# A change to a kernel

A Trainium2 kernel in raw Bass. Each change is traced through the code before it is run; then its result is given, and at the end why.

## The inputs

From the reference program:

~~~python
kernel_name = 'mk_seq_preln_d1_jaxref_r8_afb540'
_drawn_inputs = setup_inputs
def setup_inputs(seed: int=0):
    np.random.seed(seed)
    _w = jnp.asarray
    def _L0_attn_setup():
        import jax, jax.numpy as jnp
        import numpy as np
        DIM = 128
        HEADS = 16
        HEAD_DIM = 64
        key = jax.random.key(seed)
        ks = jax.random.split(key, 6)
        inner = HEADS * HEAD_DIM
        s = 0.02
        return {'x': jax.random.normal(ks[0], (2, 256, DIM), dtype=jnp.float32), 'Wq': jax.random.normal(ks[1], (DIM, inner), dtype=jnp.float32) * s, 'Wk': jax.random.normal(ks[2], (DIM, inner), dtype=jnp.float32) * s, 'Wv': jax.random.normal(ks[3], (DIM, inner), dtype=jnp.float32) * s, 'Wo': jax.random.normal(ks[4], (inner, DIM), dtype=jnp.float32) * s, 'bo': jax.random.normal(ks[5], (DIM,), dtype=jnp.float32) * s}
    _L0_attn_in = _L0_attn_setup()
    def _L0_ffn_setup():
        import jax, jax.numpy as jnp
        import numpy as np
        B, S, D_IN, D_OUT = (16, 512, 128, 128)
        ACT_BITS = 8
        QB = float(2 ** (ACT_BITS - 1) - 1)
        key = jax.random.key(seed)
        k1, k2, k3 = jax.random.split(key, 3)
        x = jax.random.normal(k1, (B, S, D_IN), dtype=jnp.float32)
        ternary_weight = jax.random.randint(k2, (D_OUT, D_IN), 0, 3, dtype=jnp.int32)
        bias = jax.random.normal(k3, (D_OUT,), dtype=jnp.float32)
        act_scale = (jnp.max(jnp.abs(x)) / QB).astype(jnp.float32)
        return {'x': x, 'ternary_weight': ternary_weight, 'bias': bias, 'act_scale': act_scale}
    _L0_ffn_in = _L0_ffn_setup()
    _d = {'L0_attn_x': _L0_attn_in['x'], 'L0_attn_Wq': _L0_attn_in['Wq'], 'L0_attn_Wk': _L0_attn_in['Wk'], 'L0_attn_Wv': _L0_attn_in['Wv'], 'L0_attn_Wo': _L0_attn_in['Wo'], 'L0_attn_bo': _L0_attn_in['bo'], 'L0_ffn_ternary_weight': _L0_ffn_in['ternary_weight'], 'L0_ffn_bias': _L0_ffn_in['bias'], 'L0_ffn_act_scale': _L0_ffn_in['act_scale']}
    _x0 = _d['L0_attn_x']
    _d['L0_attn_x'] = jax.random.normal(jax.random.fold_in(jax.random.key(seed), 1), (1, 2048, 128), dtype=_x0.dtype)
    del _x0
    return _d
def setup_inputs(seed=0):
    import zlib
    import numpy as np
    out = dict(_drawn_inputs(seed))
    spreads = {}
    factors = {'L0_attn_Wq': 8.0,
     'L0_attn_Wk': 8.0,
     'L0_attn_Wv': 4.546,
     'L0_attn_Wo': 4.562,
     'L0_attn_bo': 3.103}
    for name, (base, spread) in spreads.items():
        noise = np.random.default_rng([zlib.crc32(name.encode()), seed]).standard_normal(out[name].shape)
        drawn = base * np.exp(spread * noise) if base else spread * noise
        out[name] = jnp.asarray(drawn.astype(out[name].dtype))
    for name, factor in factors.items():
        out[name] = (out[name] * factor).astype(out[name].dtype)
    return out
~~~

## The kernel

This version passes the check below. Parts that the changes do not touch are left out, as marked.

~~~python
from contextlib import ExitStack
import numpy as np
import concourse.bass as bass
from concourse import mybir
F32 = mybir.dt.float32
F32R = mybir.dt.float32r
I32 = mybir.dt.int32
ALU = mybir.AluOpType
ACT = mybir.ActivationFunctionType
AX = mybir.AxisListType
P = 128
SEQ, DIM = 2048, 128
HEADS, HEAD = 16, 64
PAIRS = HEADS // 2
BLOCK = 512
BLOCKS = SEQ // BLOCK
TILES = SEQ // P
PER_BLOCK = BLOCK // P
UNITS = sum(PER_BLOCK * (b + 1) for b in range(BLOCKS))
# ... lines 20 to 22 left out
FIRST = 8
START_ITEMS = 54
THIRD_ITEM = (9, 11, 13, 17, 35, 37)
SPLIT = 31
# ... lines 27 to 38 left out
UNIT0 = [UNIT.index((b, 0)) for b in range(BLOCKS)]
ITEM_END = [max(k for k, it in enumerate(ITEM) if it[0] == b) + 1 for b in range(BLOCKS)]
FIRST_EVENTS = {
    1: ("v", 0, 6), 2: ("sum", -1, 3), 4: ("out", -1, 3), 5: ("v", 0, 7), 6: ("sum", 0, 0), 8: ("shift", 0, 2),
    9: ("k", 1, 0), 10: ("v", 1, 0), 11: ("q", 1, 0), 12: ("out", 0, 0), 13: ("k", 1, 1), 14: ("sum", 0, 1),
    16: ("v", 1, 1), 17: ("q", 1, 1), 18: ("out", 0, 1), 19: ("k", 1, 2), 20: ("v", 1, 2), 21: ("shift", 0, 3),
    22: ("v", 1, 3), 23: ("k", 1, 3), 24: ("v", 1, 4), 25: ("q", 1, 2), 26: ("sum", 0, 2), 28: ("v", 1, 5),
    29: ("q", 1, 3), 30: ("out", 0, 2), 31: ("shift", 1, 0), 32: ("shift", 1, 1),
}
EVENTS = {
    1: ("v", 0, 6), 2: ("sum", -1, 3), 4: ("out", -1, 3), 5: ("k", 1, 0), 6: ("sum", 0, 0), 8: ("shift", 0, 2),
    9: ("k", 1, 1), 10: ("v", 0, 7), 11: ("q", 1, 0), 12: ("out", 0, 0), 13: ("q", 1, 1), 14: ("sum", 0, 1),
    16: ("v", 1, 0), 17: ("k", 1, 2), 18: ("out", 0, 1), 19: ("shift", 0, 3), 20: ("v", 1, 1), 21: ("q", 1, 2),
# ... lines 52 to 57 stand in the diff
    50: ("prod", 0, 3),
}
LAST_ROOTS = {18: (0,), 26: (1,), 34: (2,), 45: (3,)}
LAST_WORK = {
    16: ("measure", 0), 19: ("invert", 0), 21: ("measure", 1), 22: ("round", 0), 24: ("clip", 0), 27: ("invert", 1),
    29: ("round", 1), 31: ("measure", 2), 32: ("clip", 1), 35: ("invert", 2), 38: ("round", 2), 41: ("clip", 2),
    43: ("measure", 3), 44: ("bias", 2), 46: ("invert", 3), 47: ("round", 3), 48: ("clip", 3),
    50: ("bias", 3),
}
LAST_HELP = {
    20: ("normalise", 0), 28: ("normalise", 1), 37: ("normalise", 2), 41: ("root set", 3), 46: ("normalise", 3),
}
PER_PAIR = {"k": BLOCKS, "q": BLOCKS, "v": TILES // 4, "shift": BLOCKS, "sum": BLOCKS, "out": BLOCKS,
# ... lines 71 to 73 left out
BEFORE = [
    ("ln", 0), ("split", 0), ("stats", 1), ("turn", 0), ("stats", 2), ("roots", 1), ("k", 0), ("q", 0), ("norm", 1),
    ("end", "q", 0), ("spare", "k", 0), ("end", "k", 0), ("turn", 1), ("v", 0), ("items", 0, 4), ("v", 1), ("tw", 0),
    ("k", 1), ("q", 1), ("items", 4, 8), ("end", "k", 1), ("qy rows", 1), ("end", "q", 1), ("turn", 2), ("shift", 0),
# ... lines 78 to 80 left out
    ("items", 24, 26), ("shift", 1), ("unit", 3), ("items", 26, 28), ("k", 3), ("items", 28, 30), ("values", 2),
# ... lines 82 to 84 left out
    ("v", 6), ("items", 48, 50), ("v", 7), ("items", 50, 52), ("ky rows", 1), ("unit", 7), ("sum", 0),
    ("items", 52, 54), ("values", 5), ("end", "sum", 0),
# ... lines 87 to 92 left out
class Pair:
    def __init__(self, index):
        self.index = index
    def __add__(self, n):
        return Pair(self.index + n)
    @property
    def parity(self):
        return self.index % 2
    @property
    def exists(self):
        return 0 <= self.index < PAIRS
    @property
    def is_first(self):
        return self.index == 0
# ... lines 107 to 112 stand in the diff
def wait(eng, sem, value):
    if value is not None:
        eng.wait_ge(sem, value)
def at_step(pair, s):
# ... lines 117 to 123 stand in the diff
        at_the_end = of.is_last and arg == BLOCKS - 1 and kind in ("sum", "out")
        if of.exists and not (kind == "v" and of.parity) and not at_the_end:
            return [(kind, now + rel, arg)]
    if pair.is_last and s in LAST_EVENTS:
        kind, rel, arg = LAST_EVENTS[s]
        return [(kind, pair, arg)]
# ... lines 130 to 135 stand in the diff
    return 2 * u + AHEAD
def items_at(pair, s):
    now, u = at_step(pair, s)
    found = []
    for k in range(items_before(now, u), items_before(now, u + 1)):
        of, k = (now + 1, k - ITEMS) if k >= ITEMS else (now, k)
        if of.exists:
            found.append((of, k))
    return found
def diagonal_before(k):
# ... lines 146 to 152 left out
def build(nc, x, wq, wk, wv, wo, bo, tw, fbias, ascale, out):
    with ExitStack() as ctx:
        def sb(name, shape, dt=F32):
            return ctx.enter_context(nc.sbuf_tensor(name, shape, dt))
        def ps(name, shape):
            return ctx.enter_context(nc.psum_tensor(name, shape, F32))
        def sem(name):
            return ctx.enter_context(nc.semaphore(name))
        with nc.sbuf_tensor("x_sb", [P, TILES, DIM], F32) as x_sb:
            pass
        stage = sb("stage", [P, 2, 2, BLOCK], F32R)
        xn = sb("xn", [P, TILES, DIM])
# ... lines 165 to 171 stand in the diff
        qy = [[sb(f"qy_{i}{h}", [P, BLOCK], F32R) for h in "ab"] for i in range(2)]
        v_sb = [sb(f"v_{i}", [P, TILES, 2 * HEAD]) for i in range(2)]
        probs = [sb(f"probs_{i}", [P, 2, BLOCK]) for i in range(RING)]
        acc = [sb(f"acc_{i}", [P, 2, BLOCK]) for i in range(2)]
        part_max = sb("part_max", [P, BLOCKS, 2 * PER_BLOCK, BLOCKS + 1])
        row_max = [sb(f"row_max_{i}", [P, 2 * PER_BLOCK]) for i in range(2)]
# ... lines 178 to 186 stand in the diff
        ones = sb("ones", [P, HEAD])
        stats = sb("stats", [P, TILES, 6])
        mean_var = sb("mean_var", [P, TILES, 2])
        root = sb("root", [P, TILES])
        inv = sb("inv", [P, TILES])
        fix = sb("fix", [P, TILES])
        columns = sb("columns", [P, 9])
        drift = sb("drift", [P, TILES])
        eps, bo_sb, scale_sb, scale_used, per_scale, warm, top, bottom, zero = (columns[:, n:n + 1] for n in range(9))
        fbias_sb = sb("fbias_sb", [P, DIM])
        tw_i = o_raw[:, 0:P].bitcast(I32)
        tw_f = o_norm[:, 0:P]
        twT = sb("twT", [P, P])
# ... lines 200 to 202 left out
        misc = ps("misc", [P, BLOCK])
# ... lines 204 to 207 left out
        wo_in = [sem(f"wo_in{i}") for i in range(2)]
# ... lines 209 to 227 left out
        filled = {k: sem(f"filled_{k}") for k in PER_PAIR}
# ... lines 229 to 234 left out
        k_twice = [sem(f"k_twice{c}") for c in range(BLOCKS)]
        qy_in = [sem(f"qy_in{i}") for i in range(2)]
        max_made = sem("max_made")
        max_taken = sem("max_taken")
        row_max_done = sem("row_max_done")
        scores_done = sem("scores_done")
        probs_done = sem("probs_done")
        diagonal_done = sem("diagonal_done")
        values_done = sem("values_done")
        acc_shared = sem("acc_shared")
# ... lines 245 to 250 stand in the diff
        out_done = sem("out_done")
        pool_chain = sem("pool_chain")
        unclipped, above, quant_even, quantT = (
            v_sb[0].rearrange("p t c -> p (t c)")[:, BLOCK * n:BLOCK * (n + 1)] for n in range(4))
        quant = [quant_even, w_raw.rearrange("p n c -> p (n c)")]
        ACC_POOL = [PER_BLOCK * (b + 1) - 1 for b in range(BLOCKS)]
        ACC_POOL0 = [sum(ACC_POOL[:b]) for b in range(BLOCKS)]
        ACC_POOL_PAIR = sum(ACC_POOL)
        QY_DMAS = 16 * 4
        def is_shared(pair, b):
            return b in SHARED or (pair.is_last and b == BLOCKS - 1)
        def shared_count(pair, b, n):
            blocks = [c for c in sorted(SHARED) if c < b]
            return pair.count(sum(ACC_POOL[c] for c in SHARED), sum(ACC_POOL[c] for c in blocks) + n)
# ... lines 265 to 288 left out
        def normalise(eng, ts):
            for t in ts:
                ins = eng.tensor_scalar(xn[:, t, :], x_sb[:, t, :], mean_var[:, t, 0:1], inv[:, t:t + 1],
                                        ALU.subtract, ALU.mult)
            return ins
        def split_weights(eng, pair):
            wait(eng, wraw_in, pair.count(40, 40 if pair.parity else 48))
            wait(eng, filled["q"], pair.count(BLOCKS, 0))
            if not pair.parity:
                wait(eng, filled["v"], pair.count(TILES // 4, 0))
            n = slice(0, 2) if pair.parity else slice(0, 4)
            eng.tensor_copy(w_split[:, HI, n, :], w_raw[:, n, :]).then_inc(w_hi, 1)
            wait(eng, w_hi, pair.count(1, 1))
            eng.tensor_tensor(w_split[:, LO, n, :], w_raw[:, n, :], w_split[:, HI, n, :].bitcast(F32),
                              ALU.subtract).then_inc(w_done, 1)
        def lows(kind, pair, arg):
            at = slice(BLOCK * arg, BLOCK * (arg + 1))
            his = (kx if kind == "k" else qx)[pair.parity]
            to = ky[pair.parity] if kind == "k" else his
# ... lines 308 to 310 left out
        def staged(kind, pair, c):
            n = STAGED.index((kind, pair.index, c))
            return n, stage[:, n % 2, HI, :], stage[:, n % 2, LO, :]
        def stage_dmas(n):
            return sum(96 if kind == "k" else 64 for kind, _, _ in STAGED[n % 2:n:2])
        def placed(eng, kind, pair, c):
            if pair.is_first:
# ... lines 318 to 322 left out
            else:
                n = STAGED.index((kind, pair.index, c))
# ... lines 325 to 327 left out
        def prev_event(pair, s):
            for t in range(s - 1, s - 1 - UNITS, -1):
                got = events_at(pair, t) if t >= 0 else events_at(pair + -1, t + UNITS)
                if got and got[0][0] not in AT_THE_END:
                    return got[0]
        def before_prev(n):
            for e in reversed(BEFORE[:n]):
                if e[0] in EVENT_KINDS and FIRST_BANK.get(e) == FIRST_BANK.get(BEFORE[n]):
                    return e[0], Pair(0), e[1]
        def bank(kind, pair, arg):
            named = {"max_0": max_ps[0], "max_1": max_ps[1], "st_1b": st_ps[1][:, 1, :], "o": o_ps}
            return named[FIRST_BANK[kind, arg]] if pair.is_first and (kind, arg) in FIRST_BANK else misc
        def last_bank(kind, arg):
            if kind == "out":
                return misc
            return max_ps[("qturn", "prod").index(kind)]
# ... lines 344 to 348 left out
        def spare(e):
            n = POOL_HELPS.index(e) % BLOCKS
# ... lines 351 to 353 left out
        def item_bank(pair, k):
            if pair.is_first and k in EARLY_ITEMS:
                return (max_ps[0], max_ps[1], st_ps[0][:, 0, :], st_ps[0][:, 1, :])[k % 4], 4
            return max_ps[k % 2], 2
        def event_gone(pe, kind, pair, arg):
            if kind == "sum":
                wait(pe, o_scaled, pair.count(BLOCKS, arg + 1))
            elif kind in ("k", "q") and not pair.is_first:
                pe.wait_ge(stage_lo, STAGED.index((kind, pair.index, arg)) + 1)
            elif pair.is_first and (kind, arg) in POOL_HELPS:
                pe.wait_ge(spare_full, POOL_HELPS.index((kind, arg)) + 1)
# ... lines 365 to 367 left out
        def all_steps(step):
            for n in range(PAIRS):
                for s in range(FIRST, FIRST + UNITS if n < PAIRS - 1 else max(LAST_EVENTS) + 2):
                    step(Pair(n), s)
        @block.sync
        def _(sp):
            def load_qkv(pair):
                for n, w in enumerate((wq, wk)):
                    sp.dma_start(w_raw[:, n, :], w.rearrange("k (n c) -> k n c", c=P)[:, pair.index, :]
                                 ).then_inc(wraw_in, 16)
                if not pair.parity:
                    sp.dma_start(w_raw[:, 2:4, :].rearrange("k n c -> k (n c)"),
                                 wv.rearrange("k (n c) -> k n c", c=2 * P)[:, pair.index // 2, :]).then_inc(wraw_in, 16)
# ... lines 381 to 383 left out
            def load_wo(pair):
                sp.dma_start(wo_sb[pair.parity][:, :], wo.rearrange("(n p) d -> p n d", p=P)[:, pair.index, :]
                             ).then_inc(wo_in[pair.parity], 16)
            def double_k(pair, c):
                wait(sp, hi_done["k"], pair.count(2 * BLOCKS, 2 * c + 2))
                at = slice(BLOCK * c, BLOCK * (c + 1))
                ka, kb = kx[pair.parity]
                sp.dma_start(ka[HEAD:P, at].bitcast(F32), ka[0:HEAD, at].bitcast(F32)).then_inc(k_twice[c], 16)
                sp.dma_start(kb[0:HEAD, at].bitcast(F32), kb[HEAD:P, at].bitcast(F32)).then_inc(k_twice[c], 16)
            def place(kind, pair, c):
                n, hi, lo = staged(kind, pair, c)
                at = slice(BLOCK * c, BLOCK * (c + 1))
                xa, xb = (kx if kind == "k" else qx)[pair.parity]
# ... lines 397 to 403 left out
                if kind == "k":
                    put(xa, half_b, hi, half_a)
                    put(xb, half_a, hi, half_b)
                    xa, xb = ky[pair.parity]
# ... lines 408 to 410 left out
            def fill_qy(pair, b):
                wait(sp, scores_done, pair.count(UNITS, UNIT0[b - 1] if b >= 2 else (UNIT0 + [UNITS])[b + 3] - UNITS))
                if pair.is_first:
# ... lines 414 to 417 left out
                (qa, qb), (ya, yb), rows = qx[pair.parity], qy[b % 2], shift[b % 2]
                sp.dma_start(ya[0:HEAD, :].bitcast(F32), qa[0:HEAD, at].bitcast(F32)).then_inc(qy_in[b % 2], 16)
                sp.dma_start(yb[HEAD:P, :].bitcast(F32), qb[HEAD:P, at].bitcast(F32)).then_inc(qy_in[b % 2], 16)
                wait(sp, drained["shift"], pair.count(BLOCKS, b + 1))
# ... lines 422 to 431 left out
            for c in range(BLOCKS):
                load_x(c)
                if c == 0:
                    load_qkv(Pair(0))
            sp.dma_start(bo_sb[:, :], bo.rearrange("(p o) -> p o", o=1)).then_inc(small_in, 16)
            sp.dma_start(fbias_sb[:, :], fbias.rearrange("(o d) -> o d", o=1).to_broadcast((P, DIM))).then_inc(small_in, 16)
            sp.dma_start(scale_sb[:, :], ascale.to_broadcast((P, 1))).then_inc(small_in, 16)
            sp.dma_start(tw_i[:, :], tw).then_inc(small_in, 16)
            load_wo(Pair(0))
            for e in BEFORE:
                if e[0] == "k":
                    double_k(Pair(0), e[1])
                    if e[1] == 0:
                        load_qkv(Pair(1))
                elif e[0] == "shift":
                    sp.wait_ge(consts, 3 + e[1] % 2)
                    fill_qy(Pair(0), e[1])
            def step(pair, s):
                now, u = at_step(pair, s)
                for kind, of, arg in events_at(pair, s):
                    if kind == "prod":
                        for n, (_, at) in enumerate(last_banks(kind, arg)):
                            sp.wait_ge(drained["prod"], arg + n + 1)
                            ts = slice(PER_BLOCK * arg + at.start // P, PER_BLOCK * arg + at.stop // P)
# ... lines 456 to 465 stand in the diff
                    move_v(now)
                if u == 0 and now.exists and not now.is_first:
                    fill_qy(now, 1)
                if pair.is_last and s == FIRST:
                    for n in range(2):
                        sp.wait_ge(stage_out[n], stage_dmas(len(STAGED) + n))
                    for c in range(BLOCKS):
                        load_x(c)
            out_dram = out.rearrange("o (t p) d -> p (o t) d", p=P)
            all_steps(step)
            sp.wait_ge(out_done, 16 * (BLOCKS + 1))
        @block.tensor
        def _(pe):
            def project(kind, pair, c):
                n = "qk".index(kind)
# ... lines 481 to 486 left out
                pe.matmul(to[:, :], w_split[:, LO, n, :], xT[HI][:, at], start=False, stop=True
                          ).then_inc(filled[kind], 1)
            def project_v(pair, n):
                if n == 0:
                    wait(pe, w_done, pair.count(1, 1))
                for half in range(2):
                    at = slice(P * (2 * n + half), P * (2 * n + half + 1))
                    to = misc[:, 2 * P * half:2 * P * (half + 1)]
# ... lines 495 to 498 left out
                mm.then_inc(filled["v"], 1)
            def event(kind, pair, arg, before):
                if kind == "heads":
                    pe.wait_ge(o_copied, BLOCKS * PAIRS)
                    pe.wait_ge(probs_done, UNITS * PAIRS)
                    for to, h, rs in head_banks():
                        rows = slice(HEAD * h, HEAD * (h + 1))
                        for r in rs:
                            at = slice(P * r, P * (r + 1))
                            mm = pe.matmul(to[:, at], o_raw[rows, at], wo_sb[pair.parity][rows, :], start=True,
                                           stop=True, skip_group_check=True)
                        mm.then_inc(filled["heads"], 1)
                    return
                if kind in ("qturn", "prod"):
                    pe.wait_ge(max_taken, PAIRS * ITEMS)
# ... lines 514 to 520 left out
                elif kind == "shift":
                    wait(pe, row_max_done, pair.count(BLOCKS, arg + 1))
                    pe.transpose(misc[0:2 * PER_BLOCK, 0:P], row_max[arg % 2][:, :], ident[:, :]
                                 ).then_inc(filled["shift"], 1)
                elif kind == "sum":
                    acc_ready(pe, pair, arg)
                    pe.matmul(misc[0:HEAD, :], ones[:, :], acc[arg % 2][:, A, :], start=True, stop=True)
                    pe.matmul(misc[HEAD:P, :], ones[:, :], acc[arg % 2][:, B, :], start=True, stop=True
                              ).then_inc(filled["sum"], 1)
                elif kind == "out" and pair.is_last:
                    pe.wait_ge(drained["out"], BLOCKS * (PAIRS - 2) + arg + 1)
                    to = last_bank(kind, arg)
                    for r in range(PER_BLOCK):
                        at = slice(P * r, P * (r + 1))
                        pe.matmul(to[:, at], yT[:, BLOCK * arg:BLOCK * (arg + 1)][:, at], ident[:, :],
                                  start=(r == 0), stop=False, skip_group_check=True)
                    pe.wait_ge(o_scaled, BLOCKS * (PAIRS - 1) + arg + 1)
                    if arg == 0:
                        wait(pe, wo_in[pair.parity], wo_loads(pair))
                    for r in range(PER_BLOCK):
                        at = slice(P * r, P * (r + 1))
# ... lines 542 to 547 stand in the diff
                        wait(pe, wo_in[pair.parity], wo_loads(pair))
                    pe.matmul(misc[:, :], wo_sb[pair.parity][:, :], o_norm[:, :], start=True, stop=True
                              ).then_inc(filled["out"], 1)
                elif kind == "xturn":
                    pe.wait_ge(drained["out"], BLOCKS * (PAIRS - 1))
                    for r in range(PER_BLOCK):
                        at = slice(P * r, P * (r + 1))
                        mm = pe.transpose(misc[:, at], yT[:, BLOCK * arg:BLOCK * (arg + 1)][:, at], ident[:, :])
                    mm.then_inc(filled["xturn"], 1)
                elif kind == "qturn":
                    pe.wait_ge(quant_done, arg + 1)
                    for to, at in last_banks(kind, arg):
                        for c in range(at.start, at.stop, P):
                            mm = pe.transpose(to[:, c:c + P], quant[arg % 2][:, c:c + P], ident[:, :])
                        mm.then_inc(filled[kind], 1)
                elif kind == "prod":
                    pe.wait_ge(twt_done, 1)
                    for n, (to, at) in enumerate(last_banks(kind, arg)):
# ... lines 566 to 569 left out
                        mm.then_inc(filled[kind], 1)
            def wo_loads(pair):
                return 16 * (pair.index // 2 + 1)
            def item(pair, k):
                b, h, r, ch = ITEM[k]
                if h == A and r == 0 and ch == 0:
                    placed(pe, "q", pair, b)
                    if pair.is_first:
# ... lines 578 to 583 left out
                pe.matmul(to[:, 0:w], qx[pair.parity][h][:, BLOCK * b + P * r:BLOCK * b + P * (r + 1)],
                          kx[pair.parity][h][:, first:first + w], start=True, stop=True
                          ).then_inc(max_made, 1)
            def scores(pair, u):
# ... lines 588 to 595 left out
                for h in (A, B):
                    to = st_ps[u % 2][:, h, :]
                    pe.matmul(to[:, c0:BLOCK], kx[pair.parity][h][:, keys],
                              qx[pair.parity][h][:, BLOCK * b + c0:BLOCK * (b + 1)],
                              start=True, stop=False, skip_group_check=True)
                    mm = pe.matmul(to[:, c0:BLOCK], ky[pair.parity][h][:, keys], qy[b % 2][h][:, c0:BLOCK],
                                   start=False, stop=True, skip_group_check=True)
                mm.then_inc(scores_done, 1)
            def values(pair, u):
                b, j = UNIT[u]
                if j == 0:
                    if not pair.parity:
# ... lines 608 to 614 left out
                for h in (A, B):
                    mm = pe.matmul(o_ps[HEAD * h:HEAD * (h + 1), c0:BLOCK],
                                   v_sb[pair.parity][:, j, HEAD * h:HEAD * (h + 1)],
# ... lines 618 to 620 left out
            def end_sums(pair):
                b = BLOCKS - 1
                pe.wait_ge(probs_done, UNITS * PAIRS - 1)
# ... lines 624 to 629 left out
                mm.then_inc(filled["sums"], 1)
            pe.wait_ge(consts, 1)
            for n, e in enumerate(BEFORE):
                if e[0] == "turn":
# ... lines 634 to 637 left out
                    elif c == 3:
                        pe.wait_ge(spare_full, POOL_HELPS.index(("k", 1)) + 1)
# ... lines 640 to 643 left out
                elif e[0] == "items":
                    for k in range(e[1], e[2]):
                        if k == 0:
                            pe.wait_ge(xlo_done, 1)
                            pe.wait_ge(spare_full, POOL_HELPS.index(("k", 0)) + 1)
                        elif k == 3:
                            pe.wait_ge(xlo_done, 2)
                        item(Pair(0), k)
                elif e[0] == "unit":
# ... lines 653 to 657 left out
                    scores(Pair(0), e[1])
                elif e[0] == "values":
                    if e[1] == 0:
                        event_gone(pe, BESIDE[-1][0], Pair(0), BESIDE[-1][1])
                    values(Pair(0), e[1])
                elif e[0] in EVENT_KINDS:
                    if e[0] in ("k", "q", "v"):
                        pe.wait_ge(xlo_done, e[1] + 1 if e[0] != "v" else e[1] // 2 + 1)
                    if e == ("sum", 0):
                        pe.wait_ge(dconsts, 1)
                    event(e[0], Pair(0), e[1], before_prev(n))
# ... lines 669 to 671 left out
            def step(pair, s):
                now, u = at_step(pair, s)
                if pair.is_first and s == UNITS:
# ... lines 675 to 679 left out
                if now.exists:
                    scores(now, u)
# ... lines 682 to 684 left out
                else:
                    for of, k in found:
                        item(of, k)
                    for ago in (2, 1):
                        of, v = unit_before(now, u, ago)
                        if of.exists and (now.exists or u == 0):
# ... lines 691 to 693 left out
                for kind, of, arg in events_at(pair, s):
# ... lines 695 to 697 left out
        def _(act):
            def event(kind, pair, arg):
                at = slice(BLOCK * arg, BLOCK * (arg + 1))
                if kind in ("k", "q") and not pair.is_first:
                    n, hi, lo = staged(kind, pair, arg)
                    act.wait_ge(filled[kind], pair.count(BLOCKS, arg + 1))
                    wait(act, stage_out[n % 2], stage_dmas(n) or None)
                    act.copy(hi, misc[:, :]).then_inc(stage_hi, 1)
                elif kind in ("k", "q"):
                    wait(act, filled[kind], pair.count(BLOCKS, arg + 1))
                    to = (kx if kind == "k" else qx)[pair.parity]
                    x = bank(kind, pair, arg)
                    act.copy(to[A][0:HEAD, at], x[0:HEAD, :]).then_inc(hi_done[kind], 1)
                    act.copy(to[B][HEAD:P, at], x[HEAD:P, :]).then_inc(hi_done[kind], 1)
                elif kind == "v":
                    wait(act, filled["v"], pair.count(TILES // 4, arg + 1))
                    tiles = slice(2 * arg, 2 * arg + 2)
                    both = misc.rearrange("p (t n c) -> p t n c", t=2, n=2)
                    act.copy(v_sb[0][:, tiles, :], both[:, :, 0, :])
                    wait(act, v_moved, pair.count(8, 0))
                    act.copy(xn[:, tiles, :], both[:, :, 1, :]).then_inc(drained["v"], 1)
                elif kind == "shift":
                    wait(act, qy_in[arg % 2], pair.count(2 * QY_DMAS, (arg // 2) * QY_DMAS))
                    wait(act, filled["shift"], pair.count(BLOCKS, arg + 1))
                    act.mul(shift[arg % 2][:, :], misc[0:2 * PER_BLOCK, 0:P], -1.0).then_inc(drained["shift"], 1)
                elif kind == "heads":
                    act.wait_ge(filled["out"], BLOCKS * PAIRS - 1)
                    act.wait_ge(rec_done, BLOCKS * PAIRS)
                    for n, (bank_of, h, rs) in enumerate(head_banks()):
                        if h == A:
                            continue
                        act.wait_ge(filled["heads"], n + 1)
                        for r in rs:
                            ins = act.activation(o_norm[:, P * r:P * (r + 1)], bank_of[:, P * r:P * (r + 1)], ACT.Identity,
                                                 bias=zero[:, :], scale=rec[:, PER_BLOCK * h + r:PER_BLOCK * h + r + 1])
                    ins.then_inc(heads_b, 1)
                elif kind == "qturn" and arg < BLOCKS - 1:
                    act.wait_ge(filled["qturn"], arg + 1)
                    wait(act, filled["prod"], arg or None)
                    act.copy(quantT[:, :], last_bank(kind, arg)[:, :]).then_inc(drained["qturn"], 1)
# ... lines 738 to 747 left out
            def exp(pair, u):
# ... lines 749 to 753 left out
                if of.exists:
# ... lines 755 to 757 left out
            def copy_out(pair, b):
                wait(act, values_done, pair.count(UNITS, UNIT0[b] + PER_BLOCK * (b + 1)))
                wait(act, o_scaled, pair.count(BLOCKS, b))
                act.copy(o_raw[:, :], o_ps[:, :]).then_inc(o_copied, 1)
            def unit(now, u):
                for b in range(BLOCKS):
                    of = now if b < BLOCKS - 1 else now + -1
                    if u == (UNIT0[b] + PER_BLOCK * (b + 1) + 1) % UNITS and of.exists:
                        copy_out(of, b)
                if now.exists:
                    exp(now, u)
            act.wait_ge(dconsts, 1)
            act.activation(warm[:, :], eps[:, :], ACT.Sqrt)
            for e in BEFORE:
                if e[0] == "ln":
                    take_root(slice(0, PER_BLOCK), 1)
                elif e[0] == "split":
                    act.wait_ge(wraw_in, 48)
                    act.copy(w_split[:, HI, :, :], w_raw[:, :, :]).then_inc(w_hi, 1)
                elif e[0] == "spare":
                    act.copy(spare(e[1:]), bank(e[1], Pair(0), e[2])[:, :]).then_inc(spare_full, 1)
# ... lines 779 to 782 left out
                elif e[0] == "turn":
                    c = e[1]
                    act.wait_ge(xt_turned, c + 1)
                    act.copy(xT[HI][:, BLOCK * c:BLOCK * (c + 1)], st_ps[c // 2][:, c % 2, :]).then_inc(xhi_done, 1)
                elif e[0] == "unit":
                    unit(Pair(0), e[1])
                elif e[0] in EVENT_KINDS:
                    event(e[0], Pair(0), e[1])
                    if e in POOL_HELPS and e not in SPARE_LATER:
                        if POOL_HELPS.index(e) >= BLOCKS:
                            act.wait_ge(drained["k"], POOL_HELPS.index(e) - BLOCKS + 1)
                        act.copy(spare(e), bank(e[0], Pair(0), e[1])[:, :]).then_inc(spare_full, 1)
                elif e[0] == "tw":
                    act.wait_ge(twt_turned, 1)
                    act.copy(twT[:, :], st_ps[1][:, 0, 0:P]).then_inc(twt_done, 1)
# ... lines 798 to 803 stand in the diff
                        take_root(slice(PER_BLOCK * bs[0], PER_BLOCK * (bs[-1] + 1)), 2 + bs[-1] + 1)
                    work, b = LAST_HELP.get(s, (None, None))
                    if work == "normalise":
                        help_normalise(b)
                    elif work == "root set":
                        act.activation(warm[:, :], eps[:, :], ACT.Sqrt)
                for kind, of, arg in events_at(pair, s):
                    event(kind, of, arg)
            all_steps(step)
        @block.vector
        def _(dve):
            def event(kind, pair, arg):
                at = slice(BLOCK * arg, BLOCK * (arg + 1))
                if kind in ("k", "q") and not pair.is_first:
                    n, hi, lo = staged(kind, pair, arg)
                    dve.wait_ge(stage_hi, n + 1)
                    dve.tensor_tensor(lo, misc[:, :], hi.bitcast(F32), ALU.subtract).then_inc(stage_lo, 1)
                elif kind in ("k", "q"):
                    for h, (to, hi, rows) in enumerate(lows(kind, pair, arg)):
                        wait(dve, hi_done[kind], pair.count(2 * BLOCKS, 2 * arg + h + 1))
                        ins = dve.tensor_tensor(to, bank(kind, pair, arg)[rows, :], hi, ALU.subtract)
                    ins.then_inc(drained[kind], 1)
                elif kind == "out":
                    wait(dve, filled["out"], pair.count(BLOCKS, arg + 1))
                    if pair.is_last:
                        add_attention(arg)
                    elif pair.index == PAIRS - 2:
                        dve.scalar_tensor_tensor(out=yT[:, at], in0=misc[:, :], scalar=bo_sb, in1=yT[:, at],
                                                 op0=ALU.add, op1=ALU.add).then_inc(drained["out"], 1)
                    else:
                        dve.tensor_tensor(yT[:, at], misc[:, :], yT[:, at], ALU.add).then_inc(drained["out"], 1)
                elif kind == "xturn":
                    ts = slice(PER_BLOCK * arg, PER_BLOCK * (arg + 1))
                    dve.wait_ge(filled["xturn"], 1)
                    dve.wait_ge(x_in[arg], 32)
                    dve.tensor_tensor(x_sb[:, ts, :], misc.rearrange("p (t d) -> p t d", d=DIM), x_sb[:, ts, :], ALU.add
                                      ).then_inc(drained["xturn"], 1)
                elif kind == "heads":
                    dve.wait_ge(filled["sums"], 1)
                    dve.reciprocal(rec[:, 0:2 * PER_BLOCK], st_ps[0][:, 0, 0:2 * PER_BLOCK]).then_inc(rec_done, 1)
                    dve.wait_ge(rec_done, BLOCKS * PAIRS)
                    dve.wait_ge(drained["xturn"], 1)
                    for n, (bank_of, h, rs) in enumerate(head_banks()):
                        if h == B:
                            continue
                        dve.wait_ge(filled["heads"], n + 1)
# ... lines 850 to 857 left out
                    dve.tensor_tensor(x_sb[:, ts, :], x_sb[:, ts, :], o_norm.rearrange("p (t d) -> p t d", d=DIM),
                                      ALU.add).then_inc(drained["out"], 1)
                elif kind == "qturn" and arg == BLOCKS - 1:
                    wait(dve, filled["prod"], arg or None)
                    for n, (bank_of, at) in enumerate(last_banks(kind, arg)):
                        dve.wait_ge(filled["qturn"], arg + n + 1)
                        dve.tensor_scalar(quantT[:, at], bank_of[:, at], bottom[:, :], None, ALU.max
                                          ).then_inc(drained["qturn"], 1)
                elif kind == "prod":
                    ts = slice(PER_BLOCK * arg, PER_BLOCK * (arg + 1))
                    for n, (bank_of, at) in enumerate(last_banks(kind, arg)):
                        part = slice(ts.start + at.start // P, ts.start + at.stop // P)
                        dve.wait_ge(filled["prod"], arg + n + 1)
                        dve.tensor_tensor(xn[:, part, :], bank_of[:, at].rearrange("p (t d) -> p t d", d=DIM),
                                          x_sb[:, part, :], ALU.add).then_inc(drained["prod"], 1)
            def turn_sums(pair, b):
                wait(dve, filled["sum"], pair.count(BLOCKS, b + 1))
                dve.transpose(recip[:, :], misc[:, :]).then_inc(drained["sum"], 1)
            def invert_sums(pair, b):
                wait(dve, drained["sum"], pair.count(BLOCKS, b + 1))
                dve.reciprocal(rec[:, :], recip[:, 0:BLOCK:32]).then_inc(rec_done, 1)
            def spread_sums(pair, b):
                wait(dve, rec_done, pair.count(BLOCKS, b + 1))
                dve.transpose(misc[:, :], rec[:, :].rearrange("p (s o) -> p s o", o=1).to_broadcast(
                    (P, BLOCK // 32, 32))).then_inc(spread_done, 1)
            def divide(pair, b):
                wait(dve, spread_done, pair.count(BLOCKS, b + 1))
                wait(dve, o_copied, pair.count(BLOCKS, b + 1))
                wait(dve, filled["out"], pair.count(BLOCKS, b))
                dve.tensor_tensor(o_norm[:, :], o_raw[:, :], misc[:, :], ALU.mult).then_inc(o_scaled, 1)
            def item(pair, k):
# ... lines 889 to 906 left out
                if k + 1 == ITEM_END[b]:
                    wait(dve, max_taken, pair.count(ITEMS, k + 1))
                    wait(dve, filled["shift"], pair.count(BLOCKS, b - 1))
                    dve.tensor_reduce(row_max[b % 2][:, :], part_max[:, b, :, 0:b + 2], AX.X, ALU.max
                                      ).then_inc(row_max_done, 1)
            def add_up_shared(pair, u):
# ... lines 913 to 918 left out
                if j == 1:
                    wait(dve, filled["sum"], pair.count(BLOCKS, b - 1))
# ... lines 921 to 926 left out
            def unit(now, u):
                of, v = unit_before(now, u, 1)
                if of.exists and is_shared(of, UNIT[v][0]):
# ... lines 930 to 957 left out
            def add_attention(b):
# ... lines 959 to 961 left out
                dve.tensor_tensor(x2, last_bank("out", b).rearrange("p (t d) -> p t d", d=DIM), x2, ALU.add
                                  ).then_inc(drained["out"], 1)
            def measure_again(b):
                dve.wait_ge(drained["out"], BLOCKS * (PAIRS - 1) + b + 1)
# ... lines 966 to 986 left out
            def limit(b):
                ts = block_tiles(b)
                xq = xn[:, ts.start:ts.stop, :].rearrange("p t d -> p (t d)")
                link(dve.tensor_scalar(unclipped[:, :], xq, ROUND, scale_used[:, :], ALU.subtract, ALU.mult))
                link(dve.tensor_scalar(above[:, :], unclipped[:, :], 0.0, top[:, :], ALU.max, ALU.min))
            def join(b):
                if b >= 2:
                    dve.wait_ge(filled["qturn"], b - 1)
                else:
                    dve.wait_ge(w_done, PAIRS)
# ... lines 997 to 1003 left out
            def add_bias(b):
                ts = block_tiles(b)
                x2 = x_sb[:, ts.start:ts.stop, :]
                bias = fbias_sb[:, :].rearrange("p (o d) -> p o d", o=1).to_broadcast((P, PER_BLOCK, DIM))
# ... lines 1008 to 1013 left out
            for e in BEFORE:
# ... lines 1015 to 1019 left out
                elif e[0] == "split":
                    dve.wait_ge(w_hi, 1)
                    dve.tensor_tensor(w_split[:, LO, :, :], w_raw[:, :, :], w_split[:, HI, :, :].bitcast(F32),
                                      ALU.subtract).then_inc(w_done, 1)
# ... lines 1024 to 1032 left out
                elif e[0] == "turn":
                    at = slice(BLOCK * e[1], BLOCK * (e[1] + 1))
                    dve.wait_ge(xhi_done, e[1] + 1)
                    dve.tensor_tensor(xT[LO][:, at], st_ps[e[1] // 2][:, e[1] % 2, :], xT[HI][:, at].bitcast(F32),
                                      ALU.subtract).then_inc(xlo_done, 1)
                elif e[0] == "items":
                    dve.wait_ge(consts, 2)
                    for k in range(e[1], e[2]):
                        item(Pair(0), k)
                elif e[0] == "end" and e[1] == "sum":
                    for part in (turn_sums, invert_sums, spread_sums, divide):
                        part(Pair(0), e[2])
                elif e[0] == "end" and e[1:] not in POOL_HELPS:
                    event(e[1], Pair(0), e[2])
                elif e[0] == "unit":
                    unit(Pair(0), e[1])
            dve.wait_ge(small_in, 16 * 4)
            dve.wait_ge(tw_done, 1)
            link(dve.reciprocal(per_scale[:, :], scale_used[:, :]))
            link(dve.tensor_scalar(top[:, :], scale_used[:, :], QB, 1e4, ALU.mult, ALU.min))
            link(dve.tensor_scalar(bottom[:, :], top[:, :], -1.0, None, ALU.mult))
            dve.wait_ge(consts, 5)
            def step(pair, s):
                now, u = at_step(pair, s)
                sums = []
                for kind, of, arg in events_at(pair, s - 1) if s > FIRST else ():
                    if kind == "sum":
                        sums = [(of, arg)]
                    else:
                        event(kind, of, arg)
                items = items_at(pair, s)
                for b in sums:
                    turn_sums(*b)
                for k in items[:1]:
                    item(*k)
                for b in sums:
                    invert_sums(*b)
                for k in items[1:]:
                    item(*k)
                for b in sums:
                    spread_sums(*b)
# ... lines 1074 to 1079 stand in the diff
                        measure_again(b)
                    elif work == "invert":
                        invert_again(b)
                    elif work == "round":
                        round_off(b)
                    elif work == "clip":
                        limit(b)
                        join(b)
                        if b < BLOCKS - 2:
                            add_bias(b)
# ... lines 1090 to 1093 left out
        def _(pool):
# ... lines 1095 to 1136 left out
            def add_up(pair, u):
# ... lines 1138 to 1145 left out
                if j == 1:
                    wait(pool, filled["sum"], pair.count(BLOCKS, b - 1))
# ... lines 1148 to 1157 left out
            for n, e in enumerate(BEFORE):
                if e[0] == "unit":
                    mask_diagonal(Pair(0), e[1])
                    add_up(Pair(0), e[1])
                    if e[1] == FIRST - 1:
                        split_weights(pool, Pair(1))
# ... lines 1164 to 1166 left out
                elif e[0] == "ky rows":
                    wait(pool, acc_pool, sum(UNIT[f[1]][1] > 0 for f in BEFORE[:n] if f[0] == "unit"))
                    constant_ky_rows(e[1])
                    pool.wait_ge(consts, 6)
                elif e[0] == "end" and e[1:] in POOL_HELPS:
                    done = [UNIT[f[1]] for f in BEFORE[:n] if f[0] == "unit"]
                    diagonals = sum(j >= PER_BLOCK * b for b, j in done)
                    sums = sum(j > 0 for b, j in done)
                    wait(pool, diagonal_done, diagonals or None)
                    wait(pool, acc_pool, sums or None)
                    pool.wait_ge(spare_full, POOL_HELPS.index(e[1:]) + 1)
                    (to, hi, rows), second = lows(e[1], Pair(0), e[2])
                    link(pool.tensor_tensor(to, spare(e[1:])[rows, :], hi, ALU.subtract))
                    to, hi, rows = second
                    pool.tensor_tensor(to, spare(e[1:])[rows, :], hi, ALU.subtract).then_inc(drained[e[1]], 1)
                    pool.wait_ge(drained[e[1]], e[2] + 1)
                    if e[1:] == POOL_HELPS[-1]:
                        pool.memset(yT[:, :], 0.0).then_inc(consts, 1)
                        pool.wait_ge(consts, 5)
            def step(pair, s):
                now, u = at_step(pair, s)
                if now.exists:
                    mask_diagonal(now, u)
                    if ends_late(now, u):
                        if u == UNITS - 1:
                            add_up(now, u - 1)
# ... lines 1193 to 1198 stand in the diff
_INS = ["L0_attn_x", "L0_attn_Wq", "L0_attn_Wk", "L0_attn_Wv", "L0_attn_Wo", "L0_attn_bo",
        "L0_ffn_ternary_weight", "L0_ffn_bias", "L0_ffn_act_scale"]
def kernel(**inputs):
    import concourse.bacc as bacc
    from concourse.bass_utils import run_bass_kernel_spmd
    nc = bacc.Bacc("TRN2", target_bir_lowering=False, num_devices=1)
    arrays, args = {}, []
    for name in _INS:
        a = np.ascontiguousarray(inputs[name])
        if a.ndim == 0:
            a = a.reshape(1, 1)
        arrays[f"in_{name}"] = a
        args.append(nc.dram_tensor(f"in_{name}", a.shape, mybir.dt.from_np(a.dtype), kind="ExternalInput").ap())
    args.append(nc.dram_tensor("out", (1, SEQ, DIM), F32, kind="ExternalOutput").ap())
    build(nc, *args)
    return run_bass_kernel_spmd(nc, [arrays], core_ids=[0]).results[0]["out"]
~~~

## The check

Each version is built for the chip and then run in the instruction-level simulator with its race detector on. The run must end, and the outputs must be finite and agree with the reference within bounds. A version can fail by a data race, a semaphore race, a deadlock, NaN or inf, wrong values, a read of memory that it has not written, or a refusal by the build. The simulator fills memory that was never written with NaN and refuses most reads of bytes that still belong to an earlier tile.

## Change 1, to the kernel above

~~~diff
--- before.py
+++ after.py
@@ -52,6 +52,16 @@
     22: ("v", 1, 2), 24: ("v", 1, 3), 25: ("k", 1, 3), 26: ("sum", 0, 2), 28: ("v", 1, 4),
     29: ("q", 1, 3), 30: ("out", 0, 2), 31: ("shift", 1, 0), 32: ("shift", 1, 1), 33: ("v", 1, 5),
 }
+MIDDLE_EVENTS = {
+    1: ("v", 0, 6), 2: ("sum", -1, 3), 4: ("shift", 0, 2), 5: ("k", 1, 0), 7: ("out", -1, 3), 9: ("k", 1, 1),
+    10: ("sum", 0, 0), 13: ("q", 1, 0), 14: ("v", 0, 7), 15: ("out", 0, 0), 17: ("q", 1, 1), 18: ("sum", 0, 1),
+    20: ("shift", 0, 3), 21: ("k", 1, 2), 22: ("v", 1, 0), 23: ("out", 0, 1), 24: ("v", 1, 1), 25: ("q", 1, 2),
+    26: ("sum", 0, 2), 28: ("v", 1, 2), 29: ("k", 1, 3), 30: ("shift", 1, 0), 31: ("out", 0, 2), 32: ("shift", 1, 1),
+    33: ("q", 1, 3), 34: ("v", 1, 3), 36: ("v", 1, 4), 38: ("v", 1, 5),
+}
+HI_BEHIND_SUM = 3
+LO_BEHIND_SUM = 4
+WO_SPLIT = 9
 LAST_EVENTS = {
     27: ("qturn", 0, 0), 28: ("prod", 0, 0), 34: ("xturn", 0, 3), 35: ("qturn", 0, 1), 36: ("prod", 0, 1),
     41: ("heads", 0, 3), 42: ("qturn", 0, 2), 48: ("prod", 0, 2), 49: ("qturn", 0, 3),
@@ -107,6 +117,9 @@
     @property
     def is_last(self):
         return self.index == PAIRS - 1
+    @property
+    def is_middle(self):
+        return 0 < self.index < PAIRS - 1
     def count(self, per_pair, c):
         value = per_pair * self.index + c
         return value if value > 0 else None
@@ -117,7 +130,7 @@
     return (pair + 1, s - UNITS) if s >= UNITS else (pair, s)
 def events_at(pair, s):
     now, u = at_step(pair, s)
-    table = FIRST_EVENTS if now.is_first else EVENTS
+    table = FIRST_EVENTS if now.is_first else MIDDLE_EVENTS if now.is_middle else EVENTS
     if u in table:
         kind, rel, arg = table[u]
         of = now + rel
@@ -130,6 +143,14 @@
     return []
 STAGED = [(kind, of.index, c) for n in range(PAIRS - 1) for s in range(FIRST, FIRST + UNITS)
           for kind, of, c in events_at(Pair(n), s) if kind in ("k", "q")]
+def divided_at(pair, s):
+    now, u = at_step(pair, s)
+    return [(of, arg) for kind, of, arg in events_at(pair, s) if kind == "sum" and now.is_middle]
+def is_split(pair, b):
+    return pair.index < PAIRS - 2 and (pair + (1 if b == BLOCKS - 1 else 0)).is_middle
+def splits(pair, n):
+    return sum(is_split(Pair(i), b) for i in range(pair.index) for b in range(BLOCKS)) + sum(
+        is_split(pair, b) for b in range(n))
 def items_before(now, u):
     if now.is_first:
         return START_ITEMS + 2 * (u - FIRST) + sum(t < u for t in THIRD_ITEM)
@@ -165,7 +186,11 @@
         xT = [sb(f"xT_{n}", [P, SEQ], F32R) for n in ("hi", "lo")]
         w_raw = sb("w_raw", [P, 4, P])
         w_split = sb("w_split", [P, 2, 4, P], F32R)
-        wo_sb = [sb(f"wo_{i}", [P, DIM]) for i in range(2)]
+        wo_sb, wo_lo = [], []
+        for i in range(2):
+            with nc.sbuf_tensor(f"wo_{i}", [P, DIM], F32) as wo_pair:
+                wo_sb.append(wo_pair)
+            wo_lo.append(sb(f"wo_lo_{i}", [P, DIM], F32R))
         kx = [[sb(f"kx_{i}{h}", [P, SEQ], F32R) for h in "ab"] for i in range(2)]
         ky = [[sb(f"ky_{i}{h}", [P, SEQ], F32R) for h in "ab"] for i in range(2)]
         qx = [[sb(f"qx_{i}{h}", [P, SEQ], F32R) for h in "ab"] for i in range(2)]
@@ -178,9 +203,14 @@
         shift = [sb(f"shift_{i}", [2 * PER_BLOCK, P], F32R) for i in range(2)]
         junk = sb("junk", [P, 2 * P])
         o_raw = sb("o_raw", [P, BLOCK])
-        o_norm = sb("o_norm", [P, BLOCK])
+        with nc.sbuf_tensor("o_norm", [P, BLOCK], F32) as o_norm:
+            pass
+        o_lo = sb("o_lo", [P, BLOCK], F32R)
         rec = sb("rec", [P, BLOCK // 32])
-        recip = sb("recip", [P, BLOCK])
+        with nc.sbuf_tensor("recip", [P, BLOCK], F32) as recip:
+            pass
+        o_hi = sb("o_hi", [P, BLOCK], F32R)
+        wo_hi = sb("wo_hi", [P, DIM], F32R)
         yT = sb("yT", [P, SEQ])
         ident = sb("ident", [P, P])
         mask_qk = sb("mask_qk", [P, 2 * P])
@@ -245,6 +275,10 @@
         acc_pool = sem("acc_pool")
         o_copied = sem("o_copied")
         o_scaled = sem("o_scaled")
+        o_hi_done = sem("o_hi_done")
+        o_lo_done = sem("o_lo_done")
+        wo_hi_done = sem("wo_hi_done")
+        wo_split_done = sem("wo_split_done")
         twt_turned = sem("twt_turned")
         twt_done = sem("twt_done")
         tw_done = sem("tw_done")
@@ -456,10 +490,10 @@
                             sp.dma_start(out_dram[:, ts, :], xn[:, ts, :]).then_inc(out_done, 16)
                     if kind in ("k", "q"):
                         place(kind, of, arg)
-                        if kind == "k" and arg == 0:
+                        if kind == "q" and arg == 0:
                             load_wo(of)
-                            if (of + 1).exists:
-                                load_qkv(of + 1)
+                        elif arg == 0 and (of + 1).exists:
+                            load_qkv(of + 1)
                     elif kind == "shift" and not (arg == 1):
                         fill_qy(of, arg)
                 if u == UNIT0[BLOCKS - 1] + 2 and not now.parity:
@@ -542,6 +576,12 @@
                         mm = pe.matmul(to[:, at], o_norm[:, at], wo_sb[pair.parity][:, :], start=False, stop=True,
                                        skip_group_check=True)
                     mm.then_inc(filled["out"], 1)
+                elif kind == "out" and is_split(pair, arg):
+                    pe.wait_ge(o_lo_done, splits(pair, arg + 1))
+                    pe.wait_ge(wo_split_done, pair.index + 1)
+                    pe.matmul(misc[:, :], wo_hi[:, :], o_hi[:, :], start=True, stop=False)
+                    pe.matmul(misc[:, :], wo_hi[:, :], o_lo[:, :], start=False, stop=False)
+                    pe.matmul(misc[:, :], wo_lo[pair.parity][:, :], o_hi[:, :], start=False, stop=True).then_inc(filled["out"], 1)
                 elif kind == "out":
                     wait(pe, o_scaled, pair.count(BLOCKS, arg + 1))
                     if arg == 0:
@@ -798,6 +838,9 @@
             def step(pair, s):
                 now, u = at_step(pair, s)
                 unit(now, u)
+                for of, b in divided_at(pair, s - HI_BEHIND_SUM) if u >= HI_BEHIND_SUM else ():
+                    wait(act, o_scaled, of.count(BLOCKS, b + 1))
+                    act.copy(o_hi[:, :], o_norm[:, :]).then_inc(o_hi_done, 1)
                 if pair.is_last:
                     if s in LAST_ROOTS:
                         bs = LAST_ROOTS[s]
@@ -1074,6 +1117,9 @@
                 unit(now, u)
                 for b in sums:
                     divide(*b)
+                for of, b in divided_at(pair, s - LO_BEHIND_SUM) if u >= LO_BEHIND_SUM else ():
+                    dve.wait_ge(o_hi_done, splits(of, b + 1))
+                    dve.tensor_tensor(o_lo[:, :], o_norm[:, :], o_hi[:, :].bitcast(F32), ALU.subtract).then_inc(o_lo_done, 1)
                 if pair.is_last:
                     work, b = LAST_WORK.get(s, (None, None))
                     if work == "measure":
@@ -1193,6 +1239,13 @@
                             add_up(now, u)
                     else:
                         add_up(now, u)
+                if 0 < now.index < PAIRS - 2 and u == WO_SPLIT or now.is_first and u == SPLIT:
+                    wait(pool, wo_in[now.parity], 16 * (now.index // 2 + 1))
+                    wait(pool, filled["out"], now.count(BLOCKS, BLOCKS - 1 if now.is_first else 0))
+                    pool.tensor_copy(wo_hi[:, :], wo_sb[now.parity][:, :]).then_inc(wo_hi_done, 1)
+                    pool.wait_ge(wo_hi_done, now.index + 1)
+                    pool.tensor_tensor(wo_lo[now.parity][:, :], wo_sb[now.parity][:, :], wo_hi[:, :].bitcast(F32),
+                                       ALU.subtract).then_inc(wo_split_done, 1)
                 if u == SPLIT and (now + 2).exists:
                     split_weights(pool, now + 2)
             all_steps(step)
~~~

### Trace

1. The hunks, in order.
- `MIDDLE_EVENTS`, `HI_BEHIND_SUM = 3`, `LO_BEHIND_SUM = 4`, `WO_SPLIT = 9`: a new event schedule and three offsets.
- `is_middle`: pairs 1 to 6, since `PAIRS` is 8.
- `events_at`: middle pairs use the new table.
- `divided_at`, `is_split`, `splits`: which divided blocks get a hi/lo split, and the semaphore counts.
- SBUF: `wo_i` is released and `wo_lo_i` opened, likewise `o_norm`/`o_lo` and `recip`/`o_hi`; `wo_hi` is new.
- Four semaphores: `o_hi_done`, `o_lo_done`, `wo_hi_done`, `wo_split_done`.
- SP: `load_wo` moves from the `k` event to the `q` event.
- PE: three F32R matmuls into `misc` for a split `out`.
- ACT: copies `o_norm` to `o_hi`. DVE: subtracts into `o_lo`. Pool: splits `wo` into `wo_hi` and `wo_lo`.

2. Placement. `with nc.sbuf_tensor("o_norm", [P, BLOCK], F32) as o_norm: pass` releases 2 KiB per partition, and `o_lo` of the same size is opened next. This is the form of `x_sb`/`stage`. So `o_lo` is `o_norm` in place, `o_hi` is `recip`, and `wo_lo[i]` is `wo_sb[i]`. Net growth is `wo_hi`, 512 bytes per partition. All operands of the new Pool instructions are in SBUF, so the rule against PSUM on that engine holds. The new matmuls have F32R on both sides, and their operands are written through F32R tensors. Nothing here refuses.

3. Does the new schedule deadlock over row maxima? Items per pair are 8+16+24+32 = 80. `items_before` for the first pair at u=40 gives 54+64+6 = 124, so continuity makes `AHEAD` 44. `("shift", 0, 2)` at u=4 needs item 47, which belongs to u=1. `("shift", 0, 3)` at u=20 needs item 79, at u=17. `("shift", 1, 0)` at u=30 needs item 87, at u=21, and `("shift", 1, 1)` at u=32 needs item 103, at u=29. Conversely, DVE's `wait(dve, filled["shift"], pair.count(BLOCKS, b - 1))` at item 103 needs all four shifts of the current pair, and the last is at u=20. Assuming items lie in block order, no cycle appears.

4. Weight split, pair 0. Pool at u=31 waits `filled["out"]` for 3; pair 0's outs 0 to 2 stand at 12, 18 and 30. The in-place write therefore follows the last plain read of `wo_sb[0]`. Pair 1 at u=9 waits for 4, the out of (0,3) at u=7 of pair 1, before it overwrites `wo_hi`. Pair 5 at u=9 waits for 20, which is complete after out (4,3) at u=7. PE waits `wo_split_done` for `pair.index + 1`, which is 2 for pair 1. The Pool pair is linked by `wo_hi_done`. This closes.

5. The moved load. `load_wo(Pair 2)` now follows q(2,0) at u=13 of pair 1, while out (0,3) was issued on PE at u=7. The Trainium skill's tensor page has matmuls complete in program order, and `place` follows the staging of q. So `wo_lo[0]` is no longer being read. The load for pair 7, at u=13 of pair 6, follows out (5,3) at u=7 in the same way. `load_qkv(of + 1)` stays on k. This closes.

6. The first split block is (0,3). `("sum", -1, 3)` is at u=2 of pair 1. DVE divides one step later. At u=5, ACT waits `o_scaled` for `count(4, 4)` = 4 and copies, making `o_hi_done` 1. At u=6, DVE waits for `splits(Pair 0, 4)` = 1 and makes `o_lo_done` 1. PE at u=7 waits for 1. Counts agree.

7. Can `recip` be overwritten while PE reads `o_hi`? `turn_sums` waits `filled["sum"]`, and the next sum (u=10) is behind the out at u=7 on PE. `divide` waits `filled["out"]` for the previous block before it rewrites `o_norm`. Both close for split blocks.

8. A middle trip is pair 3, block 1. `splits(Pair 3, 2)` = 1 + 4 + 4 + 2 = 11. ACT's copies up to then are 1 for (0,3), 4 each for pairs 1 and 2, and 2: also 11. Equal.

9. The last trips. `is_split` requires `pair.index < PAIRS - 2`, so index below 6, whereas `divided_at` asks only `kind == "sum" and now.is_middle`, and pair 6 is middle. Does `divided_at` return pair 6's own blocks? With `now` = 6 the table gives (5,3) at u=2, then (6,0) at 10, (6,1) at 18 and (6,2) at 26. No filter removes the last three.

10. The counts there: `splits(Pair 6, 0)` = 1 + 5·4 = 21, and `is_split(Pair 6, b)` is False for every b, so `splits(Pair 6, 1)` is also 21. Block (5,3) already brought `o_hi_done` to 21. At u=13 ACT runs `act.copy(o_hi[:, :], o_norm[:, :])`, the 22nd increment. At u=14 DVE runs `dve.wait_ge(o_hi_done, 21)`, already met, and then reads `o_hi`. That wait does not order the read behind ACT's write. It does not order DVE's overwrite of `o_norm` (as `o_lo`) behind ACT's read of `o_norm` either.

11. Could another wait order them? ACT runs the copy after `unit(now, u)` of its step, so unit 13's `probs_done` precedes the copy; but the event of that step, q(7,0), comes after the copy and raises `stage_hi`, for which DVE at step 14 waits before it subtracts, so these two are ordered. Part of `item` and `unit` on DVE is left out. The next access is separate.

12. PE's out for (6,0) at u=15. `is_split` is False, so it takes `elif kind == "out"`: `wait(pe, o_scaled, pair.count(BLOCKS, arg + 1))`, which is 25, then a matmul that reads `o_norm`. `o_scaled` 25 is raised by `divide` at DVE step 11. DVE's subtraction at step 14 writes the same bytes through `o_lo`. PE never waits for `o_lo_done` here, and DVE has no wait for this `filled["out"]` before the write. The preceding event in the table is `("v", 0, 7)` at 14, drained by ACT, not by DVE. So a DVE write and a PE read of 2 KiB per partition are unordered. On a chip, if the write comes first, PE multiplies the low residue instead of the attention output, so values would be wrong too.

13. Remaining place: the last pair is not middle, so `divided_at` is empty there, and its plain outs read `wo_sb[1]`, which Pool leaves alone because it splits only indices 0 to 5. This closes.

14. Pairs 0 to 5 are consistent. The fault comes in pair 6, where `divided_at` and `is_split` disagree: ACT and DVE still split three blocks in place, while PE treats them as unsplit. The aliases `o_norm`/`o_lo`, read by PE and written by DVE with nothing between, point to a data race. Wrong values rank behind it, since the race detector meets the accesses before outputs are compared. No earlier deadlock or refusal was found.

Verdict before the run: it fails with a data race (chance of passing: 4 in 100).

### Result

The version deadlocked.

~~~text
DeadlockException: Deadlock detected!
simulate(): machine quiescent with 45 timeline(s) still parked — deadlock:
  core 0 I-11429: parked on SemWait { wait: SyncWait { sync_type: semaphore, id: 170, ant_name: Some("probs_done"), wait_mode: sem_ge_imm, wait_value: Some(51), wait_reg: None }, receive_overhead_ns: 8 }
  core 0 I-1692: parked on SemWait { wait: SyncWait { sync_type: semaphore, id: 144, ant_name: Some("drained_out"), wait_mode: sem_ge_imm, wait_value: Some(4), wait_reg: None }, receive_overhead_ns: 29 }
  core 0 I-200: parked on SemWait { wait: SyncWait { sync_type: semaphore, id: 156, ant_name: Some("stage_hi"), wait_mode: sem_ge_imm, wait_value: Some(10), wait_reg: None }, receive_overhead_ns: 0 }
  core 0 I-6171: parked on SemWait { wait: SyncWait { sync_type: semaphore, id: 128, ant_name: 
~~~

## Why change 1 failed

Another version passed the same check. Against the failing version:

~~~diff
--- before.py
+++ after.py
@@ -145,7 +145,7 @@
           for kind, of, c in events_at(Pair(n), s) if kind in ("k", "q")]
 def divided_at(pair, s):
     now, u = at_step(pair, s)
-    return [(of, arg) for kind, of, arg in events_at(pair, s) if kind == "sum" and now.is_middle]
+    return [(of, arg) for kind, of, arg in events_at(pair, s) if kind == "sum" and is_split(of, arg)]
 def is_split(pair, b):
     return pair.index < PAIRS - 2 and (pair + (1 if b == BLOCKS - 1 else 0)).is_middle
 def splits(pair, n):
@@ -1098,7 +1098,7 @@
             def step(pair, s):
                 now, u = at_step(pair, s)
                 sums = []
-                for kind, of, arg in events_at(pair, s - 1) if s > FIRST else ():
+                for kind, of, arg in events_at(pair, s - 1) if s > FIRST or not pair.is_first else ():
                     if kind == "sum":
                         sums = [(of, arg)]
                     else:
~~~

The new table puts an event at step 7: `7: ("out", -1, 3)`. DVE handles each event one step late, through `for kind, of, arg in events_at(pair, s - 1) if s > FIRST else ():`. `all_steps` starts every pair at `FIRST` = 8. Step 7 of pair 1 is issued as s = 47 of pair 0, so its DVE half falls to pair 1 at s = 8. There `s > FIRST` is false and the event is dropped.

DVE therefore never adds out (0,3) into `yT`, and `drained["out"]` stays at 3. I-1692 waits for 4; likely it is PE before k(2,1) at u=9, whose previous event is that out. The other waits fit. k(2,1) is the tenth staged item (8 for pair 1, then k(2,0)), hence `stage_hi` 10. ACT, likely held at that event, has raised `probs_done` to 40 + 10 = 50, so 51 never comes.

Before the change the same guard was harmless, because neither `FIRST_EVENTS` nor `EVENTS` has a key 7. The rule comes from the code: an event at u = `FIRST` - 1 loses its DVE half. The repair's `or not pair.is_first` restores it, which is a cure. A chip would hang too (not run): the next instruction that raises `drained["out"]` is the DVE half of out (1,0), one step after u=15, and PE and DVE are both parked before it.

The trace in hindsight. Step 3 tested the new schedule only for row maxima and items. Nothing replayed which step of each engine consumes each key. Step 6 used the rule "DVE divides one step later" at u=2, and steps 5 and 7 relied on the out at u=7, but none followed that out to its DVE drain. The printed `if s > FIRST else ()`, with `all_steps` starting at `FIRST` = 8 and the new key 7, shows the loss. Step 14's "Pairs 0 to 5 are consistent" and "The fault comes in pair 6" are thus false as an account of this run, which stops in pair 1. Its search for an earlier deadlock missed this one, and the verdict named the wrong kind of failure.

The conflict in steps 9 and 12 stands in the printed code. `divided_at` still returns pair 6's blocks 0 to 2, `is_split` does not, and DVE's `o_lo` write aliases the `o_norm` that PE reads. The run stopped in pair 1, so it never reached this; not run. The passing version does not have it, because `divided_at` now filters with `is_split(of, arg)`.

To carry over. When a schedule table gains a key, replay that key on every engine, including engines that handle it one step late, and check the step at each pair boundary against guards such as `s > FIRST`.
